# A change to a kernel

A Trainium2 kernel in raw Bass. Each change is traced through the code before it is run; then its result is given, and at the end why.

## The inputs

From the reference program:

~~~python
kernel_name = 'mk_prb_d2_jaxref_r8_19a2d9'
~~~

The reference program's inputs, by name, type and shape:

~~~text
L0_attn_x: float32 [8, 512, 128]
L0_attn_w_in: float32 [384, 128]
L0_attn_b_in: float32 [384]
L0_attn_w_out: float32 [128, 128]
L0_attn_b_out: float32 [128]
L0_ffn_weight_q: int8 [128, 128]
L0_ffn_weight_scale: float32 [128]
L0_ffn_bias: float32 [128]
L1_attn_Wk: float32 [128, 128]
L1_attn_bk: float32 [128]
L1_attn_Wq: float32 [128, 128]
L1_attn_bq: float32 [128]
L1_attn_Wv: float32 [128, 128]
L1_attn_bv: float32 [128]
L1_ffn_norm_scale: float32 [128]
L1_ffn_w_router: float32 [8, 128]
L1_ffn_w_up: float32 [8, 512, 128]
L1_ffn_w_down: float32 [8, 128, 256]
~~~

## The kernel

This version passes the check below. Parts that the changes do not touch are left out, as marked.

~~~python
from contextlib import ExitStack
import concourse.bass as bass
from concourse import mybir
F32 = mybir.dt.float32
BF16 = mybir.dt.bfloat16
I32 = mybir.dt.int32
U32 = mybir.dt.uint32
ALU = mybir.AluOpType
ACT = mybir.ActivationFunctionType
AX = mybir.AxisListType
P = 128
NB = 8
T = 512
NT = T // P
H = 16
HD = P // H
HG = 4
STEPS = H // HG
UNITS = 2 * NT
SLOTS = STEPS * UNITS
MAGIC = 12582912.0
NEG = -1e30
ONE_PAIR = 1.0 + 16256 / 2 ** 23
QTERMS = (0, 0, 0, 1, 1, 2)
KTERMS = (0, 1, 2, 0, 1, 0)
NTERM = len(QTERMS)
MROW = NTERM * HD
QRUNS = ((0, 3, 0), (3, 2, 1), (5, 1, 2))
KRUNS = ((0, 3), (3, 2), (5, 1))
NLOAD = 2 * (len(QRUNS) + len(KRUNS) + 1)
def window(t):
    lo, hi = max(0, t - 1), min(NT, t + 2)
    return lo * P, (hi - lo) * P
def piece_of(k):
    short, j = k % 2 == 0, k // 2
    return ((0, NT - 1) if short else (1, NT - 2))[j // HG], j % HG
def bank_of(step, n, banks):
    return banks[n % 2 if len(banks) == 2 else (2 * UNITS * step + n) % len(banks)]
def ahead(u, first):
    if first and u < UNITS // 2:
        return [(1 + u // 2, v) for v in ((4, 5), (6, 7), (0, 1), (2, 3))[u]]
    return [(2, u % UNITS)]
def k_slot(h):
    return h % 2 * (H // 2) + h // 2
def layer0(nc, ctx, x, w_inT, b_in, w_outT, b_out, wqT, wscale, fbias, x1_dram, buf, later):
    parts_dram = nc.dram_tensor("parts_dram", [NB + 1, 2, 3, P, T], BF16).ap()
    base_dram = nc.dram_tensor("base_dram", [NB + 1, P, NT, P], F32).ap()
    def sb(name, shape, dt=F32):
        return ctx.enter_context(nc.sbuf_tensor(name, shape, dt))
    def sem(name):
        return ctx.enter_context(nc.semaphore(name))
    w_in = sb("w_in", [P, 3 * P])
    w_out = sb("w_out", [P, P])
    wq8 = sb("wq8", [P, P // 4], mybir.dt.int32)
    wq = sb("wq", [P, P], BF16)
    b_col = sb("b_col", [P, 2])
    bq_col = sb("bq_col", [P, 1])
    bv_row = sb("bv_row", [P, P])
    ws_row = sb("ws_row", [P, P])
    bo_row = sb("bo_row", [P, P])
    fb_row = sb("fb_row", [P, P])
# ... lines 62 to 69 stand in the diff
    mv = sb("mv", [P, NT, 2])
    veps = sb("veps", [P, NT])
    rstd = sb("rstd", [P, NT])
    xn = sb("xn", [P, NT, P])
    amax = sb("amax", [P, NT])
    xscale = sb("xscale", [P, NT])
    xrec = sb("xrec", [P, NT])
    t1 = sb("t1", [P, NT, P])
    t2 = sb("t2", [P, NT, P])
    xq = sb("xq", [P, NT, P], BF16)
    xqT = sb("xqT", [P, T], BF16)
    base0 = sb("base0", [P, NT, P])
    base1 = sb("base1", [P, NT, P])
    ffn = sb("ffn", [P, NT, P])
    base2 = sb("base2", [P, NT, P])
    base_r = sb("base_r", [P, NT, P])
    xnT = [sb(f"xnT{i}", [P, T]) for i in range(2)]
    qf, kf, rq, rk = (sb(n, [P, T]) for n in ("qf", "kf", "rq", "rk"))
    qp = sb("qp", [P, 3, T], BF16)
    kp = sb("kp", [P, 3, T], BF16)
    Qs = [sb(f"Qs{i}", [P, H // 2, T], BF16) for i in range(2)]
    Ks = [sb(f"Ks{i}", [P, H, T], BF16) for i in range(2)]
    Va = [sb(f"Va{i}", [P, NT, H, 32]) for i in range(2)]
    mneg = sb("mneg", [P, 2, NT * HG])
    mp = sb("mp", [P, 2, NT, 8], BF16)
    mT = sb("mT", [8, 2, T], BF16)
    Pb = sb("Pb", [P, NT, HG, 3 * P])
    cs = sb("cs", [P, HG, T])
    rec = sb("rec", [P, NT, H])
    ctxn = sb("ctxn", [P, NT, P])
    ctxT = sb("ctxT", [P, T])
    x1s, dma_x1 = buf["x1s"], buf["x1_stored"]
    A = [ctx.enter_context(nc.psum_tensor(f"A{i}", [P, 512], F32)) for i in range(2)]
    SB = [ctx.enter_context(nc.psum_tensor(f"SB{i}", [P, 2, 512], F32)) for i in range(2)]
    PV = ctx.enter_context(nc.psum_tensor("PV", [P, 512], F32))
    misc = ctx.enter_context(nc.psum_tensor("misc", [P, 512], F32))
    early = [A[0], A[1]] + [SB[i][:, j, :] for i in range(2) for j in range(2)]
    misc16 = misc[:, 0:256].bitcast(BF16)
    sp_passed, pool_passed, dve_passed = sem("sp_passed"), sem("pool_passed"), sem("dve_passed")
    names = """dma_w dma_x dma_base_r dma_base_w dma_pq dma_pk dma_stack dma_m dma_later pool_later
    pool_const pool_fill dve_fill pool_rs pool_ve pool_t1 pool_t2 pool_xq pool_b0 pool_b1 pool_b2 pool_rq pool_q3 pool_rk pool_k3
    pool_mask dve_const dve_bn dve_ag dve_xn dve_amax dve_xs dve_xr dve_ffn dve_max dve_mp dve_v dve_rec dve_ctx dve_x1
    act_bq act_xnT act_xqT act_qf act_q1 act_q2 act_kf act_k1 act_k2 act_exp act_pv act_mT act_ctxT
    pe_xnT pe_q pe_k pe_xqT pe_ffn pe_v pe_A pe_B pe_PV pe_mT pe_ctx pe_ctxT pe_out""".split()
    s = {n: sem(n) for n in names}
    (dma_w, dma_x, dma_base_r, dma_base_w, dma_pq, dma_pk, dma_stack, dma_m, dma_later, pool_later,
     pool_const, pool_fill, dve_fill, pool_rs, pool_ve, pool_t1, pool_t2, pool_xq, pool_b0, pool_b1, pool_b2,
     pool_rq, pool_q3, pool_rk, pool_k3,
     pool_mask, dve_const, dve_bn, dve_ag, dve_xn, dve_amax, dve_xs, dve_xr, dve_ffn, dve_max, dve_mp, dve_v,
     dve_rec, dve_ctx, dve_x1,
     act_bq, act_xnT, act_xqT, act_qf, act_q1, act_q2, act_kf, act_k1, act_k2, act_exp, act_pv, act_mT, act_ctxT,
     pe_xnT, pe_q, pe_k, pe_xqT, pe_ffn, pe_v, pe_A, pe_B, pe_PV, pe_mT, pe_ctx, pe_ctxT, pe_out) = (
        s[n] for n in names)
    NCONST = 8
    MASKS = (1, 3, 5, 6)
    NMASK = MASKS[-1]
    def batches(eng, body):
        body(0, 0, True, False)
        with eng.Fori(0, (NB - 2) // 2) as i:
            body(2 * i + 1, 1, False, False)
            body(2 * i + 2, 0, False, False)
        body(NB - 1, 1, False, True)
    block = ctx.enter_context(nc.Block())
    @block.sync
    def _(sp):
        def wait(sem, value):
            sp.wait_ge(sem, value)
            if not isinstance(value, int):
                sp.sem_inc(sp_passed)
# ... lines 139 to 146 left out
        def load_q(g, pg):
            wait(dma_pq, 16 * (g + 1))
            for par in range(2):
                for n, count, part in QRUNS:
                    r0 = 64 * par + HD * n
                    src = parts_dram[g, 0, part].rearrange("(b d a) t -> b d (a t)", b=2, d=HD)[par]
                    sp.dma_start(Qs[pg][r0:r0 + count * HD, :, :].rearrange("r a t -> r (a t)"),
                                 src.unsqueeze(0).to_broadcast([count, HD, H // 2 * T])).then_inc(dma_stack, 16)
                r0 = 64 * par + MROW
                sp.dma_start(Qs[pg][r0:r0 + 2, :, :], Qs[pg][r0 + 2:r0 + 4, :, :]).then_inc(dma_stack, 16)
        def load_k(g, pg):
            wait(dma_pk, 16 * (g + 1))
            for par in range(2):
                for n, count in KRUNS:
                    r0 = 64 * par + HD * n
                    src = parts_dram[g, 1].rearrange("s (b d a) t -> b s d (a t)", b=2, d=HD)[par, 0:count]
                    heads = Ks[pg][r0:r0 + count * HD, par * H // 2:(par + 1) * H // 2, :]
                    sp.dma_start(heads.rearrange("r a t -> r (a t)"), src).then_inc(dma_stack, 16)
        def place_max(step, hg, pg):
            wait(act_mT, step + 1)
            if not (isinstance(step, int) and step == 0):
                wait(dma_m, 32 * step)
            for par in range(2):
                r0 = 64 * par + MROW
                sp.dma_start(Qs[pg][r0:r0 + 2, 2 * hg:2 * hg + 2, :],
                             mT[4 * par:4 * par + 4, hg % 2, :]).then_inc(dma_m, 16)
# ... lines 173 to 178 left out
        for row, src in ((bv_row, b_in[2 * P:3 * P]), (ws_row, wscale), (bo_row, b_out), (fb_row, fbias)):
            sp.dma_start(row[:], src.partition_broadcast(P)).then_inc(dma_w, 16)
        wait(pool_b0, 1)
        wait(dve_xn, NT)
        load_x(1)
        store_parts(0, 0)
        store_parts(0, 1)
        wait(pool_fill, 1)
        load_q(0, 0)
        wait(dve_fill, 2)
        load_k(0, 0)
        wait(pool_b2, 1)
        sp.dma_start(base_dram[0], base2[:]).then_inc(dma_base_w, 16)
        store_parts(1, 0)
        store_parts(1, 1)
        place_max(0, 0, 0)
        wait(pool_b2, 2)
        sp.dma_start(base_dram[1], base2[:]).then_inc(dma_base_w, 16)
        wait(pool_fill, 4)
        wait(dve_fill, 4)
        def body(b, p, first, last):
            o = 1 - p
            if not last:
                wait(pool_b0, b + 2)
                wait(dve_xn, NT * (b + 2))
                load_x((b + 2) % NB)
                if not first:
                    wait(pe_B, SLOTS * b)
                load_q(b + 1, o)
            place_max(STEPS * b + 1, 1, p)
            if not last:
                load_k(b + 1, o)
            if not first:
                wait(dma_base_w, 16 * b)
                sp.dma_start(base_r[:], base_dram[b - 1]).then_inc(dma_base_r, 16)
            place_max(STEPS * b + 2, 2, p)
            if not first:
                wait(dve_x1, b)
                sp.dma_start(x1v[b - 1], x1s[:]).then_inc(dma_x1, 16)
            place_max(STEPS * b + 3, 3, p)
            if not last:
                store_parts(b + 2, 0)
                place_max(STEPS * b + 4, 0, o)
                store_parts(b + 2, 1)
                wait(pool_b2, b + 3)
                sp.dma_start(base_dram[b + 2], base2[:]).then_inc(dma_base_w, 16)
        batches(sp, body)
        wait(dma_x1, 16 * 2)
        for i in range(2):
            sp.dma_start(buf["xb"][i][:], x1v[i]).then_inc(dma_later, 16)
        for dst, src in later:
            sp.dma_start(dst[:], src).then_inc(dma_later, 16)
        wait(dve_x1, NB - 1)
        sp.dma_start(base_r[:], base_dram[NB - 1]).then_inc(dma_base_r, 16)
        wait(dve_x1, NB)
        sp.dma_start(x1v[NB - 1], x1s[:]).then_inc(dma_x1, 16)
        wait(dma_base_w, 16 * (NB + 1))
        wait(dma_stack, 16 * NLOAD * NB)
        wait(dma_later, 16 * (2 + len(later)))
    @block.gpsimd
    def _(pool):
        def wait(sem, value):
            pool.wait_ge(sem, value)
            if not isinstance(value, int):
# ... lines 243 to 252 stand in the diff
        pool.affine_select(out=mask_lo, in_=mask_lo, compare_op=ALU.is_ge, fill=NEG, base=0,
                           pattern=[[1, P]], channel_multiplier=-1).then_inc(pool_const, 1)
        pool.affine_select(out=mask_hi, in_=mask_hi, compare_op=ALU.is_ge, fill=NEG, base=0,
                           pattern=[[-1, P]], channel_multiplier=1).then_inc(pool_const, 1)
        def fill_q(i):
            pool.memset(Qs[i][:].bitcast(F32), 0.0).then_inc(pool_fill, 1)
        def fill_k(i):
            pool.memset(Ks[i][:].bitcast(F32), ONE_PAIR).then_inc(pool_fill, 1)
        fill_q(0)
        def rstd_of(g):
            wait(dve_ag, NT * (g + 1))
            pool.tensor_scalar(veps[:], mv[:, :, 1], 1e-5, None, ALU.add).then_inc(pool_ve, 1)
            wait(pool_ve, g + 1)
            pool.tensor_tensor(rstd[:], veps[:], mhalf[:], ALU.pow).then_inc(pool_rs, 1)
        def base_x(g):
            wait(dve_xn, NT * (g + 1))
            if not (isinstance(g, int) and g == 0):
                wait(pool_b1, g)
            pool.tensor_tensor(base0[:], xb[:], xn[:], ALU.add).then_inc(pool_b0, 1)
        def quant_scale(g):
            wait(dve_xr, g + 1)
            for i in range(NT):
                pool.tensor_scalar(t1[:, i, :], xn[:, i, :], xrec[:, i:i + 1], MAGIC, ALU.mult, ALU.add)\
                    .then_inc(pool_t1, 1)
        def quant_clip(g):
            wait(pool_t1, NT * (g + 1))
            pool.tensor_scalar(t2[:], t1[:], MAGIC - 128, MAGIC + 127, ALU.max, ALU.min).then_inc(pool_t2, 1)
        def quant_int(g):
            wait(pool_t2, g + 1)
            if not (isinstance(g, int) and g == 0):
                wait(pe_xqT, g)
            pool.tensor_scalar(xq[:], t2[:], MAGIC, None, ALU.subtract).then_inc(pool_xq, 1)
        def base_bias(g):
            wait(pool_b0, g + 1)
            pool.tensor_tensor(base1[:], base0[:], bsum_row[:].unsqueeze(1).to_broadcast([P, NT, P]), ALU.add)\
                .then_inc(pool_b1, 1)
        def base_ffn(g):
            wait(pool_b1, g + 1)
            wait(dve_ffn, NT * (g + 1))
            if not (isinstance(g, int) and g == 0):
                wait(dma_base_w, 16 * g)
            pool.tensor_tensor(base2[:], base1[:], ffn[:], ALU.add).then_inc(pool_b2, 1)
        def rest(g, which):
            full, tile, out, done, first_part, last_part, n = (
                (qf, qp, rq, pool_rq, act_q1, pool_q3, act_qf), (kf, kp, rk, pool_rk, act_k1, pool_k3, act_kf))[which]
            wait(n, g + 1)
            wait(first_part, g + 1)
            pool.tensor_tensor(out[:], full[:], tile[:, 0, :], ALU.subtract).then_inc(done, 1)
        def third(g, which):
            tile, r, done, second, last = ((qp, rq, pool_q3, act_q2, dma_pq), (kp, rk, pool_k3, act_k2, dma_pk))[which]
            wait(second, g + 1)
            if not (isinstance(g, int) and g == 0):
                wait(last, 16 * g)
            pool.tensor_tensor(tile[:, 2, :], r[:], tile[:, 1, :], ALU.subtract).then_inc(done, 1)
        def masks(b, hg, kt):
            wait(act_exp, SLOTS * b + UNITS * hg + 2 * kt + 2)
            if kt > 0:
                blk = Pb[:, kt, :, 0:P]
                pool.affine_select(out=blk, in_=blk, compare_op=ALU.is_ge, fill=0.0, base=0,
                                   pattern=[[0, HG], [1, P]], channel_multiplier=-1).then_inc(pool_mask, 1)
            if kt < NT - 1:
                w = window(kt)[1]
                blk = Pb[:, kt, :, w - P:w]
                pool.affine_select(out=blk, in_=blk, compare_op=ALU.is_ge, fill=0.0, base=0,
                                   pattern=[[0, HG], [-1, P]], channel_multiplier=1).then_inc(pool_mask, 1)
# ... lines 318 to 343 left out
        def body(b, p, first, last):
            g = b + 2
            for u in range(SLOTS):
# ... lines 347 to 368 left out
                if u % 2 == 1:
                    masks(b, u // UNITS, (u % UNITS) // 2)
# ... lines 371 to 377 left out
    def _(act):
# ... lines 379 to 384 left out
        def evac_q(g):
            act.wait_ge(pe_q, g + 1)
            if isinstance(g, int) and g == 0:
# ... lines 388 to 393 left out
        def evac_k(g):
            act.wait_ge(pe_k, g + 1)
            if not (isinstance(g, int) and g == 0):
# ... lines 397 to 407 left out
        def evac_mT(step, hg):
            act.wait_ge(pe_mT, step + 1)
            if not (isinstance(step, int) and step < 2):
                act.wait_ge(dma_m, 32 * (step - 1))
            act.activation(mT[:, hg % 2, :], misc16[0:8, :], ACT.Copy).then_inc(act_mT, 1)
        def exp(b, u):
            hg, kt, half = u // UNITS, (u % UNITS) // 2, u % 2
            w = window(kt)[1]
            act.wait_ge(pe_B, SLOTS * b + u + 1)
            if not (isinstance(b, int) and b == 0 and hg == 0) and half == 0:
                act.wait_ge(pe_PV, NT * (STEPS * b + hg - 1) + kt + 1)
            act.activation(Pb[:, kt, 2 * half:2 * half + 2, 0:w], SB[u % 2][:, :, 0:w], ACT.Exp).then_inc(act_exp, 1)
        def evac_pv(step, hg):
            act.wait_ge(pe_PV, NT * (step + 1))
            if hg == 0 and not (isinstance(step, int) and step == 0):
# ... lines 423 to 451 left out
                        evac_xnT(b + 2, p)
                    if u == 20:
                        evac_q(b + 2)
                    if u == 22:
                        evac_k(b + 2)
                    if u == 23:
                        second(b + 2, 0)
                    if u == 24:
                        evac_xqT(b + 2)
                    if u == 25:
                        second(b + 2, 1)
        batches(act, body)
        evac_pv(STEPS * NB - 1, STEPS - 1)
        evac_ctxT(NB - 1)
    @block.vector
    def _(dve):
        def bn(g, tiles):
            dve.wait_ge(dma_x, 16 * (g + 1))
            for i in tiles:
                nc.vector.bn_stats(stats[:, i, :], xb[:, i, :]).then_inc(dve_bn, 1)
        def ag(g):
            for i in range(NT):
                dve.wait_ge(dve_bn, NT * g + i + 1)
                if not isinstance(g, int):
                    dve.sem_inc(dve_passed)
                nc.vector.bn_aggr(mv[:, i, :], stats[:, i, :]).then_inc(dve_ag, 1)
        def norm(g, tiles):
            if 0 in tiles:
                dve.wait_ge(pool_rs, g + 1)
                if not (isinstance(g, int) and g == 0):
                    dve.wait_ge(pe_xnT, g)
                    dve.wait_ge(pool_t1, NT * g)
            for i in tiles:
                nc.vector.tensor_scalar(xn[:, i, :], xb[:, i, :], mv[:, i, 0:1], rstd[:, i:i + 1],
                                        ALU.subtract, ALU.mult).then_inc(dve_xn, 1)
        def absmax(g):
            dve.wait_ge(dve_xn, NT * (g + 1))
            nc.vector.tensor_reduce(amax[:], xn[:], AX.X, ALU.max, apply_absolute_value=True).then_inc(dve_amax, 1)
        def scales(g):
            dve.wait_ge(dve_amax, g + 1)
            if not (isinstance(g, int) and g == 0):
                dve.wait_ge(dve_ffn, NT * g)
            nc.vector.tensor_scalar(xscale[:], amax[:], 1e-6, 1.0 / 127.0, ALU.max, ALU.mult).then_inc(dve_xs, 1)
            dve.wait_ge(dve_xs, g + 1)
            nc.vector.reciprocal(xrec[:], xscale[:]).then_inc(dve_xr, 1)
        def ffn_out(g, tiles):
            if 0 in tiles:
                dve.wait_ge(pe_ffn, g + 1)
                if not (isinstance(g, int) and g == 0):
                    dve.wait_ge(pool_b2, g)
            for i in tiles:
                nc.vector.scalar_tensor_tensor(ffn[:, i, :], misc[:, i * P:(i + 1) * P], xscale[:, i:i + 1],
                                               ws_row[:], ALU.mult, ALU.mult).then_inc(dve_ffn, 1)
        def evac_v(g, pg):
            dve.wait_ge(pe_v, g + 1)
            if isinstance(g, int) and g == 0:
                dve.wait_ge(dve_const, 6)
            elif not (isinstance(g, int) and g == 1):
                dve.wait_ge(pe_PV, STEPS * NT * (g - 1))
            nc.vector.tensor_tensor(Va[pg][:, :, :, 0:HD], misc[:].rearrange("p (i h d) -> p i h d", i=NT, d=HD),
                                    bv_row[:].rearrange("p (h d) -> p h d", d=HD).unsqueeze(1)
                                    .to_broadcast([P, NT, H, HD]), ALU.add).then_inc(dve_v, 1)
        def maxima(step, u, par, banks=A):
# ... lines 515 to 523 stand in the diff
                dve.wait_ge(pe_mT, step - 1)
            src = mneg[:, par, :].rearrange("p (q a b) -> p q b a", a=2, b=2)
            dst = mp[:, par, :, :].rearrange("p q (b s a) -> p q b s a", b=2, s=2)
            nc.vector.tensor_copy(dst[:, :, :, 0, :], src).then_inc(dve_mp, 1)
            dve.wait_ge(dve_mp, 2 * step + 1)
            nc.vector.tensor_tensor(dst[:, :, :, 1, :], src, dst[:, :, :, 0, :], ALU.subtract).then_inc(dve_mp, 1)
        def context(g, qb, bank):
            v = bank[:].rearrange("p (h w) -> p h w", w=32)
            dve.wait_ge(pe_ctx, NT * g + qb + 1)
            nc.vector.reciprocal(rec[:, qb, :], v[:, :, HD:HD + 1].rearrange("p h w -> p (h w)")).then_inc(dve_rec, 1)
            dve.wait_ge(dve_rec, NT * g + qb + 1)
            nc.vector.tensor_tensor(ctxn[:, qb, :].rearrange("p (h d) -> p h d", d=HD), v[:, :, 0:HD],
                                    rec[:, qb, :].unsqueeze(2).to_broadcast([P, H, HD]), ALU.mult).then_inc(dve_ctx, 1)
        def out_x1(g):
            dve.wait_ge(pe_out, g + 1)
            dve.wait_ge(dma_base_r, 16 * (g + 1))
            nc.vector.tensor_tensor(x1s[:].rearrange("p i d -> p (i d)"), misc[:],
                                    base_r[:].rearrange("p i d -> p (i d)"), ALU.add).then_inc(dve_x1, 1)
        def clear_k(i):
            for par in range(2):
                heads = slice(H // 2, H) if par == 0 else slice(0, H // 2)
                nc.vector.memset(Ks[i][64 * par:64 * par + 64, heads, :].bitcast(F32), 0.0).then_inc(dve_fill, 1)
        bn(0, range(NT))
        ag(0)
        norm(0, range(NT))
        absmax(0)
        scales(0)
        dve.wait_ge(dma_w, 16 * NCONST)
        nc.vector.tensor_copy(wq[:], wq8[:].bitcast(mybir.dt.int8)).then_inc(dve_const, 1)
        nc.vector.tensor_tensor(bsum_row[:], bo_row[:], fb_row[:], ALU.add).then_inc(dve_const, 1)
        dve.wait_ge(pool_fill, 2)
        clear_k(0)
        bn(1, range(NT))
        ag(1)
        norm(1, range(NT))
        for va in Va:
            nc.vector.memset(va[:], 0.0).then_inc(dve_const, 1)
        dve.wait_ge(dve_const, 4)
        for va in Va:
            nc.vector.memset(va[:, :, :, HD:HD + 1], 1.0).then_inc(dve_const, 1)
        dve.wait_ge(pool_fill, 3)
        clear_k(1)
        ffn_out(0, range(NT))
# ... lines 567 to 572 stand in the diff
        for u in range(UNITS // 2):
            maxima(1, u, 1, early)
        ffn_out(1, range(NT))
        def body(b, p, first, last):
            for u in range(SLOTS):
                hg = u // UNITS
                step = STEPS * b + hg
                if u == 2 and first:
                    max_parts(1, 1)
                for n, v in ahead(u, first):
                    if not (last and hg + n >= STEPS):
                        maxima(step + n, v, (hg + n) % 2)
                if u % UNITS == 1 and not (first and hg == 0) and not (last and hg == STEPS - 1):
                    max_parts(step + 1, (hg + 1) % 2)
                if u == 3 and not last:
                    evac_v(b + 1, 1 - p)
                if u in (5, 7, 9, 11) and not first:
                    context(b - 1, (u - 5) // 2, misc)
                if u == 15 and not first:
                    out_x1(b - 1)
                if not last:
                    if u in (4, 6):
                        bn(b + 2, range(u - 4, u - 2))
                    if u == 7:
                        ag(b + 2)
                    if 10 <= u < 14:
                        norm(b + 2, [u - 10])
                    if u == 14:
                        absmax(b + 2)
                    if u == 15:
                        scales(b + 2)
                    if u >= SLOTS - NT:
                        ffn_out(b + 2, [u - (SLOTS - NT)])
            if not first:
                dve.wait_ge(dma_x1, 16 * b)
        batches(dve, body)
        for qb in range(NT):
            context(NB - 1, qb, (misc, A[0], A[1], PV)[qb])
        out_x1(NB - 1)
    @block.tensor
    def _(pe):
        def turn_xn(g, before):
            pe.wait_ge(dve_xn, NT * (g + 1))
            pe.wait_ge(*before)
            for i in range(NT):
                mm = nc.tensor.transpose(misc[:, i * P:(i + 1) * P], xn[:, i, :], ident[:])
            mm.then_inc(pe_xnT, 1)
        def project(g, pg, which, done, before):
            pe.wait_ge(act_xnT, g + 1)
            pe.wait_ge(*before)
            nc.tensor.matmul(misc[:], w_in[:, which * P:(which + 1) * P], xnT[pg][:], start=True, stop=True)\
                .then_inc(done, 1)
        def values(g, pg, before):
            pe.wait_ge(act_xnT, g + 1)
            pe.wait_ge(*before)
            for i in range(NT):
                mm = nc.tensor.matmul(misc[:, i * P:(i + 1) * P], xnT[pg][:, i * P:(i + 1) * P],
                                      w_in[:, 2 * P:3 * P], start=True, stop=True)
            mm.then_inc(pe_v, 1)
        def turn_xq(g, before):
            pe.wait_ge(pool_xq, g + 1)
            pe.wait_ge(*before)
            for i in range(NT):
                mm = nc.tensor.transpose(misc16[:, i * P:(i + 1) * P], xq[:, i, :], ident16[:])
            mm.then_inc(pe_xqT, 1)
        def ffn_mm(g, before):
            pe.wait_ge(act_xqT, g + 1)
            pe.wait_ge(*before)
            for i in range(NT):
                mm = nc.tensor.matmul(misc[:, i * P:(i + 1) * P], xqT[:, i * P:(i + 1) * P], wq[:],
                                      start=True, stop=True)
            mm.then_inc(pe_ffn, 1)
        def piece(step, n, hgs, pg, banks=A):
            qb, h = piece_of(n)
            h += HG * hgs
            lo, w = window(qb)
            idx = 16 * step + n
            if not (isinstance(step, int) and idx < len(banks)):
# ... lines 651 to 663 stand in the diff
            for qb in range(NT):
                mm = nc.tensor.transpose(misc16[0:8, qb * P:(qb + 1) * P], mp[:, par, qb, :], ident16[:])
            mm.then_inc(pe_mT, 1)
        def scores(b, u, p):
            hg, kt, half = u // UNITS, (u % UNITS) // 2, u % 2
            lo, w = window(kt)
            if u % UNITS == 0:
                pe.wait_ge(dma_m, 32 * (STEPS * b + hg + 1))
            if not (isinstance(b, int) and b == 0 and u < 2):
                pe.wait_ge(act_exp, SLOTS * b + u - 1)
            else:
                pe.wait_ge(dve_max, 3 * UNITS - 2 + 2 * u)
            for j in range(2):
                h = HG * hg + 2 * half + j
                mm = nc.tensor.matmul(SB[u % 2][:, j, 0:w], Ks[p][:, k_slot(h), kt * P:(kt + 1) * P],
                                      Qs[p][:, h // 2, lo:lo + w], start=True, stop=True)
            mm.then_inc(pe_B, 1)
        def attend(step, hg, kt, p):
            pe.wait_ge(pool_mask, NMASK * step + MASKS[kt])
            if kt == 0 and not (isinstance(step, int) and step == 0):
                pe.wait_ge(act_pv, step)
            lo, w = window(kt)
            for c in range(HG):
                mm = nc.tensor.matmul(PV[32 * c:32 * c + 32, lo:lo + w], Va[p][:, kt, HG * hg + c, :],
                                      Pb[:, kt, c, 0:w], start=kt == 0, stop=True, skip_group_check=True,
                                      tile_position=(0, 32 * c))
            mm.then_inc(pe_PV, 1)
        def turn_ctx(g, qb, bank, before):
            pe.wait_ge(act_pv, STEPS * (g + 1))
            pe.wait_ge(*before)
            for hg in range(STEPS):
                mm = nc.tensor.transpose(bank[:, hg * P:(hg + 1) * P], cs[:, hg, qb * P:(qb + 1) * P], ident[:])
            mm.then_inc(pe_ctx, 1)
        def turn_ctxn(g, before):
            pe.wait_ge(dve_ctx, NT * (g + 1))
            pe.wait_ge(*before)
            for qb in range(NT):
                mm = nc.tensor.transpose(misc[:, qb * P:(qb + 1) * P], ctxn[:, qb, :], ident[:])
            mm.then_inc(pe_ctxT, 1)
        def out_mm(g):
            pe.wait_ge(act_ctxT, g + 1)
            for i in range(NT):
# ... lines 706 to 712 stand in the diff
        project(0, 0, 0, pe_q, (act_xnT, 1))
        project(0, 0, 1, pe_k, (act_q1, 1))
        turn_xn(1, (act_k1, 1))
        project(1, 1, 0, pe_q, (act_xnT, 2))
        project(1, 1, 1, pe_k, (act_q1, 2))
        turn_xq(0, (act_k1, 2))
        pe.wait_ge(dve_const, 1)
        ffn_mm(0, (act_xqT, 1))
        values(0, 0, (dve_ffn, NT))
        pe.wait_ge(dma_stack, 16 * NLOAD)
        for n in range(2 * UNITS):
            piece(0, n, 0, 0, early)
        turn_max(0, 0, (dve_v, 1))
        for n in range(UNITS):
            piece(1, n, 1, 0, early)
            if n == 3:
                turn_xq(1, (act_mT, 1))
        ffn_mm(1, (act_xqT, 2))
        def body(b, p, first, last):
            o = 1 - p
            for u in range(SLOTS):
                hg, v = u // UNITS, u % UNITS
                step = STEPS * b + hg
                if not last and u == 2 * UNITS:
                    pe.wait_ge(dma_stack, 16 * NLOAD * (b + 2))
                scores(b, u, p)
                for k, unit in ahead(u, first):
                    if not (last and hg + k >= STEPS):
                        for n in (2 * unit, 2 * unit + 1):
                            piece(step + k, n, (hg + k) % STEPS, p if hg + k < STEPS else o)
                if u == 2 and not first:
                    turn_max(step + 1, 1, (dve_ffn, NT * ((b + 2) if not last else NB)))
                elif u == 3 and first:
                    turn_max(step + 1, 1, (dve_ffn, 2 * NT))
                elif u == 10:
                    turn_max(step + 1, 0, (dve_ctx, NT * (b - 1) + 3) if not first else (act_mT, step + 1))
                elif u == 18:
                    turn_max(step + 1, 1, (act_xnT, b + 3) if not last else (dve_x1, b))
                elif u == 26 and not last:
                    turn_max(step + 1, 0, (act_xqT, b + 3))
                if u == 3 and not last:
                    values(b + 1, o, (act_mT, STEPS * b + 2))
                if not first:
                    if u in (5, 7, 9, 11):
                        turn_ctx(b - 1, (u - 5) // 2, misc, {5: (dve_v, b + 2) if not last else (act_mT, STEPS * b + 2),
                                                       11: (act_mT, STEPS * b + 3)}
                                 .get(u, (dve_ctx, NT * (b - 1) + (u - 5) // 2)))
                    if u == 12:
                        turn_ctxn(b - 1, (act_mT, STEPS * b + 3))
                    if u == 14:
                        out_mm(b - 1)
                if not last:
                    if u == 16:
                        turn_xn(b + 2, (dve_x1, b) if not first else (act_mT, STEPS * b + 3))
                    if u == 20:
                        project(b + 2, p, 0, pe_q, (act_mT, STEPS * b + 4))
                    if u == 22:
                        project(b + 2, p, 1, pe_k, (act_q1, b + 3))
                    if u == 24:
                        turn_xq(b + 2, (act_k1, b + 3))
                    if u == 28:
                        ffn_mm(b + 2, (act_mT, STEPS * b + 5))
                if v in (1, 3) and not (first and hg == 0):
# ... lines 776 to 781 left out
        for qb in range(NT):
            turn_ctx(NB - 1, qb, (misc, A[0], A[1], PV)[qb], (act_mT, STEPS * NB))
# ... lines 784 to 793 left out
    def sb(name, shape, dt=F32):
        return ctx.enter_context(nc.sbuf_tensor("l1_" + name, shape, dt))
# ... lines 796 to 806 left out
def layer1(nc, ctx, x1, buf, xs, x2b, tab, w_up, w_dn, w_up_in, w_dn_in):
    def sb(name, shape, dt=F32):
        return ctx.enter_context(nc.sbuf_tensor(name, shape, dt))
# ... lines 810 to 840 left out
    mneg = sb("l1_mneg", [P, NT])
# ... lines 842 to 856 left out
    S = [sb(f"S{i}", [P, NE], BF16) for i in range(2)]
# ... lines 858 to 879 left out
    XV = ctx.enter_context(nc.psum_tensor("l1_XV", [P, 512], F32))
    QK = ctx.enter_context(nc.psum_tensor("l1_QK", [P, 512], F32))
    RT = ctx.enter_context(nc.psum_tensor("l1_RT", [P, 512], F32))
    OU = ctx.enter_context(nc.psum_tensor("l1_OU", [P, 512], F32))
    sp_passed, pool_passed, dve_passed = (sem("l1s_passed_" + n) for n in ("sp", "pool", "dve"))
# ... lines 885 to 889 left out
    pool_const, pool_ve, pool_me, pool_inv, pool_base = (s[n] for n in "const ve rms_e inv base".split())
    act_pay1, act_pay2, act_up, act_sq, act_xnT, act_q, act_k, act_exp, act_em, act_bqs = (
        s[n] for n in "pay1 pay2 up sq xnT qT kT exp em bqs".split())
    dve_const, dve_bn, dve_ag, dve_xn, dve_max, dve_v, dve_rec, dve_vs, dve_out, dve_ra, dve_rb, dve_fin = (
# ... lines 894 to 909 left out
    def _(sp):
        def wait(sem, value):
            sp.wait_ge(sem, value)
            if not isinstance(value, int):
                sp.sem_inc(sp_passed)
# ... lines 915 to 920 left out
        def body(g, p, last, prior):
            if not last:
                wait(pool_base, g + 1)
                if not (isinstance(g, int) and g == 0):
# ... lines 925 to 935 left out
    def _(pool):
        def wait(sem, value):
            pool.wait_ge(sem, value)
            if not isinstance(value, int):
                pool.sem_inc(pool_passed)
        def root_0():
            wait(dve_ag, NT)
            pool.tensor_scalar(arg[:, 0, :], mv[:, :, 1], 1e-5, None, ALU.add).then_inc(pool_ve, 1)
            wait(pool_ve, 1)
            pool.tensor_tensor(inv[1][:, 0, :], arg[:, 0, :], mhalf[:], ALU.pow).then_inc(pool_inv, 1)
        def roots(g, pg):
            wait(act_sq, NT * (g + 1))
            pool.tensor_scalar(arg[:, 1, :], ssq[:], 1.0 / P, 1e-6, ALU.mult, ALU.add).then_inc(pool_me, 1)
            wait(dve_ag, NT * (g + 2))
            pool.tensor_scalar(arg[:, 0, :], mv[:, :, 1], 1e-5, None, ALU.add).then_inc(pool_ve, 1)
# ... lines 951 to 953 left out
        def base_of(g, pg):
            wait(dve_xn, NT * (g + 1))
            if not (isinstance(g, int) and g < 2):
                wait(dve_out, g - 1)
            pool.tensor_tensor(base[pg][:], xb[pg][:], xn[pg][:], ALU.add).then_inc(pool_base, 1)
# ... lines 959 to 967 left out
        pool.memset(mhalves[:], -0.5).then_inc(pool_const, 1)
        pool.iota(iota8i[:], [[1, NE]], base=0, channel_multiplier=0).then_inc(pool_const, 1)
        pool.iota(dest_i[:], [[TOPK * P, NT], [1, TOPK]], base=0, channel_multiplier=TOPK).then_inc(pool_const, 1)
        pool.iota(tile_i[:], [[1, NTILES]], base=0, channel_multiplier=0).then_inc(pool_const, 1)
        pool.iota(nine_i[:], [[1, NE + 1]], base=0, channel_multiplier=0).then_inc(pool_const, 1)
        wait(pool_const, NCP)
# ... lines 974 to 984 left out
    def _(act):
# ... lines 986 to 1023 left out
        def body(g, p, last, prior):
            if not last:
                evac_xnT(g + 1)
            for kt in range(NT):
                act.wait_ge(dve_max, NT * g + kt + 1)
                act.wait_ge(pe_out, g)
                act.wait_ge(dve_rec, NT * g)
                act.activation(pr[:, kt, :], Sb[kt][:], ACT.Exp, bias=mneg[:, kt:kt + 1],
# ... lines 1032 to 1042 left out
    def _(dve):
        def stat(g, pg):
            if not (isinstance(g, int) and g < 2):
                dve.wait_ge(dma_x, 16 * (g - 1))
            if not (isinstance(g, int) and g == 0):
# ... lines 1048 to 1050 left out
            for i in range(NT):
                dve.wait_ge(dve_bn, NT * g + i + 1)
                if not isinstance(g, int):
                    dve.sem_inc(dve_passed)
                nc.vector.bn_aggr(mv[:, i, :], stats[:, i, :]).then_inc(dve_ag, 1)
        def norm_of(g, pg):
            dve.wait_ge(pool_inv, g + 1)
            if not (isinstance(g, int) and g < 2):
# ... lines 1059 to 1062 left out
        def evac_v(g, pg):
            dve.wait_ge(pe_v, g + 1)
            nc.vector.tensor_tensor(v[pg][:], XV[:].rearrange("p (i d) -> p i d", i=NT),
                                    bvr[:].unsqueeze(1).to_broadcast([P, NT, P]), ALU.add).then_inc(dve_v, 1)
        def route_a(g, pg):
            done = [RA * g]
            def step(ins, wait=True):
                ins.then_inc(dve_ra, 1)
                done[0] = done[0] + 1
                if wait:
                    dve.wait_ge(dve_ra, done[0])
                    if not isinstance(g, int):
                        dve.sem_inc(dve_passed)
# ... lines 1076 to 1086 left out
            step(nc.vector.tensor_tensor(M[pg][:], oh[pg][:, :, 0, :], oh[pg][:, :, 1, :], ALU.add), False)
            step(nc.vector.tensor_tensor(dm[:], mx[:, :, 1], mx[:, :, 0], ALU.subtract))
        def ranks(g, last):
# ... lines 1090 to 1092 left out
            if not (isinstance(g, int) and g == 0):
                dve.wait_ge(dve_rb, RB * g)
            nc.vector.tensor_tensor(Re[:], RT[:, 64:64 + NT * NE].rearrange("p (i e) -> p i e", e=NE),
                                    ebase[:].unsqueeze(1).to_broadcast([P, NT, NE]), ALU.add).then_inc(dve_rb, 1)
        def route_b(g, p):
# ... lines 1098 to 1108 left out
            step(nc.vector.tensor_reduce(posf[:], prod[:], AX.X, ALU.add))
            step(nc.vector.tensor_copy(pos[p][:], posf[:]), False)
            step(nc.vector.tensor_reduce(msum[:], M[p][:].rearrange("p i e -> p e i"), AX.X, ALU.add))
            step(nc.vector.tensor_tensor(S[1 - p][:], S[p][:], msum[:], ALU.add), False)
            step(nc.vector.tensor_scalar(dest[:], dest[:], float(TOPK * T), None, ALU.add))
            dve.wait_ge(act_em, g + 1)
            step(nc.vector.tensor_scalar(den[:], em[:], 1.0, None, ALU.add))
# ... lines 1116 to 1127 left out
        dve.wait_ge(pool_const, NCP)
        nc.vector.tensor_copy(iota8[:], iota8i[:]).then_inc(dve_const, 1)
        nc.vector.tensor_scalar(ebase[:], iota8i[:], float(CAP), None, ALU.mult).then_inc(dve_const, 1)
        nc.vector.tensor_scalar(dest[:], dest_i[:], -float(TOPK * T), None, ALU.add).then_inc(dve_const, 1)
# ... lines 1132 to 1142 left out
        def step(ins, wait=True):
# ... lines 1144 to 1147 left out
        def rows_to_pad():
            dve.wait_ge(pe_cnt, 1)
            step(nc.vector.tensor_copy(cnt[:], RT[:, 128:128 + NE]))
            step(nc.vector.tensor_tensor(padp[:], cnt[0:1, :], ebase[0:1, :], ALU.add))
            step(nc.vector.tensor_copy(padi[:], padp[:]), False)
        def body(g, p, last, prior):
# ... lines 1154 to 1157 left out
            for kt in range(NT):
                dve.wait_ge(pe_S, NT * g + kt + 1)
                dve.wait_ge(act_exp, NT * g)
                nc.vector.tensor_reduce(mneg[:, kt:kt + 1], Sb[kt][:], AX.X, ALU.max, negate=True)\
                    .then_inc(dve_max, 1)
# ... lines 1163 to 1180 left out
            nc.vector.tensor_tensor(x2b[:, bass.ds(g * NT, NT), :], OU[:].rearrange("p (i d) -> p i d", i=NT),
                                    base[p][:], ALU.add).then_inc(dve_out, 1)
        batches(dve, body)
        step(nc.vector.tensor_scalar(nt_a[:], cnt[:], 1.0 / P, (P - 1) / P - (P - 1) / (2 * P), ALU.mult, ALU.add))
        step(nc.vector.tensor_scalar(nt_f[:], nt_a[:], MAGIC, MAGIC, ALU.add, ALU.subtract))
        step(nc.vector.tensor_tensor(cprod[:], upto[:], nt_f[0:1, :].unsqueeze(1).to_broadcast([1, NE, NE]), ALU.mult))
        step(nc.vector.tensor_reduce(cum[:], cprod[:], AX.X, ALU.add))
        step(nc.vector.tensor_tensor(cx[:], cum[:], nt_f[0:1, :], ALU.subtract))
        step(nc.vector.scalar_tensor_tensor(vals[:, 0:NE], cx[:], -float(P), ebase[0:1, :], ALU.mult, ALU.add), False)
# ... lines 1190 to 1192 left out
        step(nc.vector.tensor_reduce(et[:], le[:], AX.X, ALU.add))
# ... lines 1194 to 1196 left out
        step(nc.vector.tensor_reduce(bt[:], pv9[:], AX.X, ALU.add))
        step(nc.vector.scalar_tensor_tensor(bt2[:], tile_f[:], float(P), bt[:], ALU.mult, ALU.add))
# ... lines 1199 to 1201 left out
    def _(pe):
        def turn(g, pg):
            pe.wait_ge(dve_xn, NT * (g + 1))
            pe.wait_ge(dve_v, g)
            for i in range(NT):
                mm = nc.tensor.transpose(XV[:, i * P:(i + 1) * P], xn[pg][:, i, :], ident[:])
            mm.then_inc(pe_xnT, 1)
        def rank(g, p, last):
            pe.wait_ge(dve_ra, RA * (g + 1))
            if not (isinstance(g, int) and g == 0):
                pe.wait_ge(dve_rb, RB * g)
            for i in range(NT):
# ... lines 1214 to 1217 left out
                mm = nc.tensor.matmul(out, ones[:], S[p][:], start=False, stop=True)
            mm.then_inc(pe_rank, 1)
# ... lines 1220 to 1231 left out
        def values(g):
            for i in range(NT):
                mm = nc.tensor.matmul(XV[:, i * P:(i + 1) * P], xnT[:, i * P:(i + 1) * P], wv[:],
                                      start=True, stop=True)
            mm.then_inc(pe_v, 1)
        def router(g):
            if not (isinstance(g, int) and g == 0):
                pe.wait_ge(dve_rb, RB * (g - 1) + 1)
            for i in range(NT):
                mm = nc.tensor.matmul(RT[:, i * NE:(i + 1) * NE], xnT[:, i * P:(i + 1) * P], wrs[:],
                                      start=True, stop=True)
            mm.then_inc(pe_r, 1)
# ... lines 1244 to 1249 left out
        def body(g, p, last, prior):
# ... lines 1251 to 1269 left out
            for i in range(NT):
                for kt in range(NT):
                    mm = nc.tensor.matmul(OU[:, i * P:(i + 1) * P], pr[:, kt, i * P:(i + 1) * P], vs[:, kt, :],
                                          start=kt == 0, stop=kt == NT - 1)
            mm.then_inc(pe_out, 1)
        batches(pe, body)
def experts(nc, ctx, xs, yk, w_up, w_dn, tab, ident):
    def sb(name, shape, dt=F32):
        return ctx.enter_context(nc.sbuf_tensor(name, shape, dt))
# ... lines 1279 to 1289 left out
    HT = [ctx.enter_context(nc.psum_tensor(f"HT{i}", [P, 512], F32)) for i in range(2)]
    DN = [ctx.enter_context(nc.psum_tensor(f"DN{i}", [P, 512], F32)) for i in range(2)]
# ... lines 1292 to 1301 left out
    def lag(t0, t, n):
        return not isinstance(t0, int) or t0 + t >= n
    def more(t0, r):
        return not isinstance(t0, int) or t0 + r + 1 < NTILES
    block = ctx.enter_context(nc.Block())
    @block.sync
    def _(sp):
        def wait(sem, value):
            sp.wait_ge(sem, value)
            if not isinstance(value, int):
                sp.sem_inc(sp_passed)
# ... lines 1313 to 1322 left out
    def _(pool):
        def wait(sem, value):
            pool.wait_ge(sem, value)
            if not isinstance(value, int):
                pool.sem_inc(pool_passed)
# ... lines 1328 to 1380 left out
    def _(pe):
# ... lines 1382 to 1386 left out
        def turn_h(t, r, some):
# ... lines 1388 to 1390 left out
            for j in range(2):
                mm = nc.tensor.transpose(HT[r % 2][:, j * P:(j + 1) * P], h[r % 2][:, j * P:(j + 1) * P], ident[:])
            mm.then_inc(pe_hT, 1)
        def down(t, r, some, e):
# ... lines 1395 to 1397 left out
            for j in range(2):
                mm = nc.tensor.matmul(DN[r % 2][:, 0:P], hT[r % 2][:, j * P:(j + 1) * P],
                                      w_dn[:, bass.ds(e * 2 + j, 1), :].rearrange("p a d -> p (a d)"),
                                      start=j == 0, stop=j == 1)
            mm.then_inc(pe_dn, 1)
# ... lines 1403 to 1433 left out
def combine(nc, ctx, yk, x2b, out):
# ... lines 1435 to 1447 left out
    def _(dve):
        for b in range(NB):
            dve.wait_ge(loaded[b], 16)
            nc.vector.tensor_tensor(ysum[:, b], yb[:, b, :, 0, :], yb[:, b, :, 1, :], ALU.add).then_inc(added, 1)
            dve.wait_ge(added, b + 1)
            nc.vector.tensor_tensor(res[:, b], ysum[:, b], x2b[:, b * NT:(b + 1) * NT, :], ALU.add).then_inc(done, 1)
# ... lines 1454 to 1465 left out
        def sb(name, shape, dt=F32):
            return outer.enter_context(nc.sbuf_tensor(name, shape, dt))
# ... lines 1468 to 1511 left out
~~~

## The check

Each version is built for the chip and then run in the instruction-level simulator with its race detector on. The run must end, and the outputs must be finite and agree with the reference within bounds. A version can fail by a data race, a semaphore race, a deadlock, NaN or inf, wrong values, a read of memory that it has not written, or a refusal by the build. The simulator fills memory that was never written with NaN and refuses most reads of bytes that still belong to an earlier tile.

## Change 1, to the kernel above

~~~diff
--- before.py
+++ after.py
@@ -62,8 +62,8 @@
     bsum_row = sb("bsum_row", [P, P])
     ident = buf["ident"]
     ident16 = sb("ident16", [P, P], BF16)
-    mask = sb("mask", [P, 2, P], BF16)
-    mask_lo, mask_hi = mask[:, 0, :], mask[:, 1, :]
+    mask = sb("mask", [P, 3 * P])
+    mask_lo, mask_hi = mask[:, 0:P], mask[:, 2 * P:3 * P]
     mhalf = sb("mhalf", [P, NT])
     xb = sb("xb", [P, NT, P])
     stats = sb("stats", [P, NT, 6])
@@ -243,10 +243,9 @@
                 pool.sem_inc(pool_passed)
         pool.memset(ident[:], 0.0).then_inc(pool_const, 1)
         pool.memset(ident16[:], 0.0).then_inc(pool_const, 1)
-        pool.memset(mask_lo, 0.0).then_inc(pool_const, 1)
-        pool.memset(mask_hi, 0.0).then_inc(pool_const, 1)
+        pool.memset(mask[:], 0.0).then_inc(pool_const, 1)
         pool.memset(mhalf[:], -0.5).then_inc(pool_const, 1)
-        wait(pool_const, 5)
+        wait(pool_const, 4)
         for m in (ident, ident16):
             pool.affine_select(out=m[:], in_=m[:], compare_op=ALU.not_equal, fill=1.0, base=0,
                                pattern=[[-1, P]], channel_multiplier=1).then_inc(pool_const, 1)
@@ -515,9 +514,12 @@
             for n in (2 * u, 2 * u + 1):
                 qb, h = piece_of(n)
                 dve.wait_ge(pe_A, 16 * step + n + 1)
-                nc.vector.tensor_reduce(mneg[:, par, qb * HG + h:qb * HG + h + 1],
-                                        bank_of(step, n, banks)[:, 0:window(qb)[1]], AX.X, ALU.max,
-                                        negate=True).then_inc(dve_max, 1)
+                if not isinstance(step, int):
+                    dve.sem_inc(dve_passed)
+                w, skip = window(qb)[1], P if qb == 0 else 0
+                scores_of = bank_of(step, n, banks)[:, 0:w]
+                nc.vector.tensor_tensor_reduce(scores_of, scores_of, mask[:, skip:skip + w], -1.0, 3e38, ALU.add, ALU.min,
+                                               mneg[:, par, qb * HG + h:qb * HG + h + 1]).then_inc(dve_max, 1)
         def max_parts(step, par):
             dve.wait_ge(dve_max, 16 * (step + 1))
             if not (isinstance(step, int) and step < 2):
@@ -567,6 +569,7 @@
         evac_v(0, 0)
         absmax(1)
         scales(1)
+        dve.wait_ge(pool_const, 8)
         for u in range(UNITS):
             maxima(0, u, 0, early)
         max_parts(0, 0)
@@ -651,13 +654,7 @@
                 pe.wait_ge(dve_max, idx - len(banks) + 1)
             out = bank_of(step, n, banks)
             nc.tensor.matmul(out[:, 0:w], Qs[pg][:, h // 2, qb * P:(qb + 1) * P], Ks[pg][:, k_slot(h), lo:lo + w],
-                             start=True, stop=True)
-            if 0 < qb < NT - 1:
-                ends, masks = out[:, 0:4 * P].rearrange("p (n w) -> p n w", w=2 * P)[:, :, 0:P], mask[:]
-            else:
-                ends, masks = (out[:, w - P:w], mask_hi) if qb == 0 else (out[:, 0:P], mask_lo)
-            mm = nc.tensor.matmul(ends, ident16[:], masks, start=False, stop=True, skip_group_check=True)
-            mm.then_inc(pe_A, 1)
+                             start=True, stop=True).then_inc(pe_A, 1)
         def turn_max(step, par, before):
             pe.wait_ge(dve_mp, 2 * (step + 1))
             pe.wait_ge(*before)
@@ -706,7 +703,7 @@
                 mm = nc.tensor.matmul(misc[:, i * P:(i + 1) * P], ctxT[:, i * P:(i + 1) * P], w_out[:],
                                       start=True, stop=True)
             mm.then_inc(pe_out, 1)
-        pe.wait_ge(pool_const, 9)
+        pe.wait_ge(pool_const, 8)
         pe.wait_ge(dma_w, 16 * NCONST)
         pe.wait_ge(dve_const, 1)
         turn_xn(0, (dve_xn, NT))
~~~

### Trace

1. The hunks, in order.
 - Buffers: `mask` goes from BF16 `[P, 2, P]` (512 B per partition) to F32 `[P, 3 * P]` (1536 B). `mask_lo` is columns 0:128 and `mask_hi` is columns 256:384.
 - Pool constants: two mask memsets become one over all of `mask`, and the wait on `pool_const` goes from 5 to 4.
 - `maxima`: `tensor_reduce` becomes `tensor_tensor_reduce`, which reads a PSUM bank and `mask`, writes the bank in place and puts its reduction in `mneg`. A `dve_passed` increment appears when `step` is symbolic.
 - DVE preamble: a wait on `pool_const` for 8 before the first `maxima`.
 - `piece`: the identity matmul that added the mask is removed, and `pe_A` moves to the score matmul.
 - PE preamble: `pool_const` 9 becomes 8.

2. Count of `pool_const`. The memsets are `ident`, `ident16`, `mask`, `mhalf`: 4. The loop `for m in (ident, ident16)` adds 2, and the `mask_lo` and `mask_hi` selects add 1 each: 8. The wait for 4 can be met only by the four memsets, since every select is issued after it. This matters because Pool cores may run ahead between instructions, but the wait separates the zero fill from the selects. Both waits for 8 require every constant. An ACT wait in the omitted lines cannot be seen.

3. Is every mask column written before its first DVE read? The memset covers 0:384, the selects rewrite 0:128 and 256:384, and the middle 128:256 stays zero. The first reader is `maxima(0, 0, 0, early)`, directly after `dve.wait_ge(pool_const, 8)`. Later readers follow on the same queue, behind that wait. No unwritten or half-built mask can be read.

4. Does each window meet the right mask? For `qb = 0`, `window` gives lo 0, w 256; `skip` is 128, so the slice is 128:384, zero then hi. The old code put `mask_hi` at `w - P:w`, which agrees. For `qb = 1` and `2`, w is 384 and skip 0: lo, zero, hi; the old strided form put `mask` on blocks 0 and 2. For `qb = 3`, lo is 256, w 256, slice 0:256: lo then zero, matching `out[:, 0:P], mask_lo`. All slices fit in 384 columns and both inputs have width w.

5. Values. The positional arguments are `-1.0, 3e38, ALU.add, ALU.min`. Taken as scale, starting value, elementwise op and reduction, the result is min of -(score + mask), started at 3e38. That equals the negated maximum the old `negate=True` produced. A masked element becomes about +1e30, finite in fp32 and never the minimum because the diagonal block is unmasked; 3e38 is below the fp32 maximum. The Trainium skill does not give this instruction's argument order, so a small doubt remains there.

6. Operand legality. The Trainium skill's PSUM page allows a VectorE instruction at most one tensor input from PSUM and wants 4-byte writes. Here in0 is a PSUM bank, in1 is SBUF `mask`, the output is fp32 PSUM, and the reduction goes to fp32 SBUF `mneg`. With only one SBUF tensor input, the two-quadrant hang does not apply. Output and in0 are the same addresses element for element, and a PSUM operand excludes the two-port modes that change the order.

7. The bank is now written by DVE as well as read. Can PE overwrite it early? `piece` waits `dve_max >= idx - len(banks) + 1`. With six early banks, idx 6 reuses bank 0 and waits for 1, the completion of piece 0. The last early pieces are idx 20 to 23 in `SB`. `scores` at u = 0 waits 3*8-2 = 22, covering idx 20 and 21 in `SB[0]`; u = 1 waits 24, covering `SB[1]`. Idx 24 uses `A[0]`, last used by idx 18, and waits for 23. In a middle trip, b = 3, step 14, n = 0 gives idx 224 and a wait for 223, i.e. idx 222 in the same `A[0]` is done. The last idx 511 waits 510, covering idx 509 in `A[1]`. The increment is on the DVE instruction itself, so the new write is finished too.

8. Could PE and DVE collide in the other direction? DVE waits `pe_A >= 16 * step + n + 1`, and that increment now sits on the only matmul of the piece. Removing the second matmul drops no wait: none stood between the two. The count stays one per piece. Every score matmul has `start=True`, so DVE data left in the bank is overwritten, whatever the written-bits hold.

9. Final reuse of `A`. `turn_ctx(NB - 1, qb, ...)` puts transposes into `A[0]` and `A[1]` after `(act_mT, STEPS * NB)`, which is 32. That follows the last `turn_max`, which follows `dve_mp`, and `max_parts` waits `dve_max >= 16 * (step + 1)` = 512. The in-place writes are complete by then.

10. `mneg` hazards. `max_parts` waits for all 16 reductions of its step before reading, so the reduction outputs are visible. A later `maxima` of the same parity comes behind `max_parts` on the same queue, in the old places, and the second part's `dve_mp` is still waited on by `turn_max`. The writer changes but the slice and order do not.

11. Can the `dve_passed` increment race? In the loop it follows each `pe_A` wait, on DVE alone, like the one in `ag`. No printed line waits on `dve_passed`. The blocking wait still precedes the reduction on the same queue.

12. Can the new DVE wait deadlock? Pool reaches the mask selects after only its own wait for 4, before `rstd_of` or any DVE dependence. PE's wait for 8 rests on the same instructions. No cycle is formed.

13. Other readers and space. PE no longer reads `mask`; `ident16` still serves `turn_xq` and `turn_max`. The growth is 1 KiB per partition, and the full total cannot be formed with allocations omitted.

14. Weighing. No fault was found. The riskiest access is the in-place DVE write of the score bank, closed by `pe.wait_ge(dve_max, idx - len(banks) + 1)` with the increment on that instruction. What remains is how the builder and simulator take `tensor_tensor_reduce` with a min reduction, plus unseen `pool_const` waits. The forecast is a pass.

Verdict before the run: it passes the check (chance of passing: 82 in 100).

### Result

The version passed the check. It also gave the right result on a Trainium2 chip.

## Why change 1 passed

A near version failed with a data race:

~~~text
RaceCondition: Single-core race (core 0)
WRITE(masked) without proper synchronization with prior op WRITE(masked) which is DVE instruction #46, but this WRITE is only synchronized with DVE instructions through #44.
Prior Instruction I-1853 : DVE TENSOR_TENSOR_REDUCE_ADD_MIN wait:S[pe_A]>=1 out=[dt.bfloat16@masked_set:[[384, 128], [1, 256]], dt.float32@mneg_set:[[32, 128], [1, 1]]] in=[dt.float32@A0_set:[[512, 128], [1, 256]], dt.float32@mask_set+128:[[384, 128], [1, 256]], 300000000000000000000000000000000000000, -1] isa_opcode=174 verify=True op_name=TENSOR_TENSOR_REDUCE_ADD_MIN rd1_en=True subdim=0 shape=CustomDveShape.TTSS imm2=0.0 row=1 perf_max=0 stateful=False 
[cut]
~~~

From that version to this one:

~~~diff
--- before.py
+++ after.py
@@ -65,5 +65,4 @@
     mask = sb("mask", [P, 3 * P])
     mask_lo, mask_hi = mask[:, 0:P], mask[:, 2 * P:3 * P]
-    masked = sb("masked", [P, 3 * P], BF16)
     mhalf = sb("mhalf", [P, NT])
     xb = sb("xb", [P, NT, P])
@@ -519,6 +518,6 @@
                     dve.sem_inc(dve_passed)
                 w, skip = window(qb)[1], P if qb == 0 else 0
-                nc.vector.tensor_tensor_reduce(masked[:, 0:w], bank_of(step, n, banks)[:, 0:w],
-                                               mask[:, skip:skip + w], -1.0, 3e38, ALU.add, ALU.min,
+                scores_of = bank_of(step, n, banks)[:, 0:w]
+                nc.vector.tensor_tensor_reduce(scores_of, scores_of, mask[:, skip:skip + w], -1.0, 3e38, ALU.add, ALU.min,
                                                mneg[:, par, qb * HG + h:qb * HG + h + 1]).then_inc(dve_max, 1)
         def max_parts(step, par):
~~~

The easiest place to break is the full-width output that `tensor_tensor_reduce` must write, which the old `tensor_reduce` did not have. Here it goes back into `scores_of`, the bank just read.

Consecutive reductions use different banks. A bank's next DVE write waits `dve.wait_ge(pe_A, 16 * step + n + 1)`. That increment comes from the PE matmul that refilled the bank, and that matmul sits behind `pe.wait_ge(dve_max, idx - len(banks) + 1)`. With six early banks, idx 6 waits for 1; with two, idx 224 waits for 223, so idx 222 is complete. The earlier in-place write is therefore finished before the later one, through PE.

The near version wrote every reduction to one tile, `masked[:, 0:w]`. Its message names the earlier write: I-1853, DVE #46, waiting `pe_A>=1` on `A0`, so the first reduction. The other write is not named; likely the next reduction. It was synchronized only through #44, because `pe_A` orders score banks and nothing ordered reuse of `masked`.

The rule comes from the message: a second DVE write needs synchronization with the first, and queue order did not count. The vector-engine skill page likewise says the DRAIN gap is not a visibility fence. What `masked` would do on a chip is not run.

The trace in hindsight. The forecast was right. Steps 7 and 8 decide it: PE's `dve_max` wait and DVE's `pe_A` wait together order successive writes of one bank. The trace tested DVE against PE and did not spell out the DVE-to-DVE pair that the near version broke, though its chain covers that pair. Recounted: 22 and 24 for `scores`, 23 for idx 24, 223 for idx 224, 510 for idx 511, and 32 and 512 at the end all hold.



The result settles step 5's doubt about argument order and the min reduction, and step 14's about whether the builder accepts the instruction. Any `pool_const` waits in the left-out lines remained unseen; no failure came from them.

To carry over. When a DVE reduction is replaced by one that also writes a full elementwise output, check what orders successive writes of that output: an output in the score bank inherits the bank's `pe_A`/`dve_max` handshake, while one shared scratch tile needs its own wait.
